# A change to a kernel

A Trainium2 kernel in raw Bass. Each change is traced through the code before it is run; then its result is given, and at the end why.

## The inputs

The reference program's inputs, by name, type and shape:

~~~text
L0_attn_x: float32 [2, 1024, 128]
L0_attn_w_qkv: float32 [384, 128]
L0_attn_w_out: float32 [128, 128]
L0_attn_b_out: float32 [128]
L0_ffn_Wg: float32 [128, 8]
L0_ffn_w1: float32 [128, 512]
L0_ffn_w2: float32 [512, 128]
L1_attn_in_proj_w: float32 [512, 128]
L1_attn_in_proj_b: float32 [512]
L1_attn_conv_w: float32 [256, 1, 4]
L1_attn_conv_b: float32 [256]
L1_attn_x_proj_w: float32 [40, 256]
L1_attn_dt_proj_w: float32 [256, 8]
L1_attn_dt_proj_b: float32 [256]
L1_attn_A_log: float32 [256, 16]
L1_attn_D_param: float32 [256]
L1_attn_out_proj_w: float32 [128, 256]
L1_attn_out_proj_b: float32 [128]
L1_ffn_w_up: float32 [512, 128]
L1_ffn_w_down: float32 [128, 512]
~~~

## The kernel

This version passes the check below. Parts that the changes do not touch are left out, as marked.

~~~python
from contextlib import ExitStack
import concourse.bass as bass
from concourse import mybir
F32 = mybir.dt.float32
BF16 = mybir.dt.bfloat16
ALU = mybir.AluOpType
ACT = mybir.ActivationFunctionType
AX = mybir.AxisListType
P = 128
CH = 512
TPC = CH // P
LN_EPS = 1e-5
RMS_EPS = 1e-8
F32_EPS = 1.1920928955078125e-07
MASKED = -1.0e30
def macaron_kernel(nc, x_in, w_qkvT, w_outT, b_out, Wg, w1, w2, in_wT, in_b, conv_w, conv_b,
                   xp_wT, dt_wT, dt_b, A_log, D_param, op_wT, op_b, upT, downT, out):
    B, L, D = x_in.shape
    T = B * L
    NT = T // P
    NC = T // CH
    TPB = L // P
    E = Wg.shape[1]
    DFF = w1.shape[1]
    KB = DFF // P
    H, HD, WIN = 16, 8, 64
    JG = 4
    HPG = H // JG
    DI = in_wT.shape[1] // 2
    HV = DI // P
    DC = conv_w.shape[1]
    NS = A_log.shape[1]
    RK = dt_wT.shape[0]
    KS3 = 3 * 2 * NS
    x_src = x_in.rearrange("b (t p) d -> p (b t) d", p=P)
    x_dst = out.rearrange("b (t p) d -> p (b t) d", p=P)
    with ExitStack() as ctx:
        def sb(name, shape, dt=F32):
            return ctx.enter_context(nc.sbuf_tensor(name, shape, dt))
        def sem(name):
            return ctx.enter_context(nc.semaphore(name))
        x = sb("x", [P, NT * D])
        wproj = sb("wproj", [P, 4 * P + 2 * DI])
        wqkv, wo, win = wproj[:, 0:3 * P], wproj[:, 3 * P:4 * P], wproj[:, 4 * P:]
        bo = sb("bo", [P, P])
        wg = sb("wg", [P, E])
        wmoe = sb("wmoe", [P, 2 * DFF])
        w1s, w2s = wmoe[:, 0:DFF], wmoe[:, DFF:].rearrange("p (k n) -> p k n", n=P)
        wup = sb("wup", [P, DFF])
        wdn = sb("wdn", [P, KB, P])
        bin_ = sb("bin_", [P, 2 * HV])
        cw = sb("cw", [P, HV, DC])
        cb = sb("cb", [P, HV])
        wx = sb("wx", [P, HV, KS3 + RK])
        wdt = sb("wdt", [P, DI])
        alog = sb("alog", [P, HV * NS])
        aneg = sb("aneg", [P, HV * NS])
        dpar = sb("dpar", [P, HV])
        wop = sb("wop", [P, HV, P])
        bop = sb("bop", [P, P])
        ident = sb("ident", [P, P])
        identb = sb("identb", [P, P], BF16)
# ... lines 63 to 69 stand in the diff
        zeros = sb("zeros", [P, TPC])
        lnpow = sb("lnpow", [P, 2 * TPC])
        carrier = sb("carrier", [P, 64])
        stats = sb("stats", [P, TPC, 6])
        mv = sb("mv", [P, TPC, 2])
        veps = sb("veps", [P, 2 * TPC])
        powers = sb("powers", [P, 2 * TPC])
        sd = sb("sd", [P, TPC])
        rr = sb("rr", [P, TPC])
        nscale = sb("nscale", [P, TPC])
        xnT = sb("xnT", [P, 2 * CH])
        xn, xT = xnT[:, 0:CH], xnT[:, CH:2 * CH]
        rows = sb("rows", [P, NS, L])
        crep, brep = rows[:, 0:12, :], rows[:, 12:16, :]
        shared = rows[:, :, :].rearrange("p n l -> p (n l)")
        def home(at, *dims):
            size = 1
            for d in dims:
                size *= d
            names = "abcd"[:len(dims)]
            flat = shared[:, at:at + size]
            if len(dims) == 1:
                return flat
            return flat.rearrange(f"p ({' '.join(names)}) -> p {' '.join(names)}", **dict(zip(names, dims)))
        hT = home(0, KB, CH)
        hsq = home(2048, KB, CH)
        aw = home(4096, DFF)
        ssum = home(7104, CH)
        top = sb("top", [P, TPC, 8])
        topd = sb("topd", [P, TPC, 8])
        tope = sb("tope", [P, TPC, 8])
        gz = sb("gz", [P, 8, TPC])
        g12 = sb("g12", [P, TPC, 2])
        gn = sb("gn", [P, TPC, 2])
        gs = sb("gs", [P, TPC])
        asum = sb("asum", [P, 2])
        thr = sb("thr", [P, 4])
        qraw = ssum
        qm = home(8192, HPG, T)
        mask1 = home(4608, P).bitcast(BF16).rearrange("p (f k) -> p f k", f=2)
        smax = sb("smax", [P, H])
        rden = sb("rden", [P, H])
        cx = sb("cx", [P, H, HD])
        cxT = sb("cxT", [P, P])
        xb = home(7680, 2, HV, DC - 1 + CH)
        cacc = [home(9744, HV, CH), home(10768, HV, CH)]
        u = sb("u", [P, HV, T])
        g = sb("g", [P, HV, T])
        s3 = [sb(f"s3{b}", [KS3, L], BF16) for b in range(2)]
        delta = sb("delta", [P, B * HV, L])
        va = home(4736, 2, 2 * TPC, H * (HD + 1)).rearrange("p c w (h e) -> p c w h e", e=HD + 1)
        ssub = g[:, 0, :].rearrange("p (j n) -> p j n", j=JG)
        pT = g[:, 1, :].rearrange("p (j n) -> p j n", j=JG)
        spare = delta[:, :, :].rearrange("p i l -> p (i l)")
        kT = spare[:, 0:B * (64 + L)].rearrange("p (b n) -> p b n", b=B)
        xw = spare[:, 2304:2304 + 2 * (64 + CH)].rearrange("p (c n) -> p c n", c=2)
        du = [sb(f"du{i}", [P, L]) for i in range(2)]
        dBu = [sb(f"dBu{i}", [P, L]) for i in range(3)]
        hst = [sb(f"hst{i}", [P, L]) for i in range(3)]
        hC = [sb(f"hC{i}", [P, L]) for i in range(4)]
        ysb = sb("ysb", [P, L])
        xdbc = [ysb, wmoe]
        c_dram = nc.dram_tensor("c_rows", [B, 2 * NS, L], F32, kind="Internal")
        bk01 = ctx.enter_context(nc.psum_tensor("bk01", [P, 1024], F32))
        bk2345 = ctx.enter_context(nc.psum_tensor("bk2345", [P, 2048], F32))
        bk23, bk45 = bk2345[:, 0:1024], bk2345[:, 1024:2048]
        bank = [bk01[:, 0:512], bk01[:, 512:1024], bk23[:, 0:512], bk23[:, 512:1024]]
        bk67 = ctx.enter_context(nc.psum_tensor("bk67", [P, 1024], F32))
        psT, bank5 = bk45[:, 0:512], bk45[:, 512:1024]
        psG, psQ = bk67[:, 0:512], bk67[:, 512:1024]
        psD = [psQ, bank5]
        w_in = sem("w_in")
        x_inp = [sem(f"x_inp{c}") for c in range(NC)]
        w_gate, w_up, w_down = sem("w_gate"), sem("w_up"), sem("w_down")
        set_pool = sem("set_pool")
        set_attn = sem("set_attn")
        set_ssm = sem("set_ssm")
        set_front = sem("set_front")
        set_pool_step = sem("set_pool_step")
        set_act = sem("set_act")
        set_dve = sem("set_dve")
        set_dve_step = sem("set_dve_step")
        out_done = sem("out_done")
        def layer_norm_semaphores(name, ternary=False):
            return {
                "stats": sem(name + "_stats"),
                "ln_step": sem(name + "_lnstep"),
                "nscale": sem(name + "_nscale") if ternary else None,
                "root": sem(name + "_root"),
                "xn": sem(name + "_xn"),
                "xpose": sem(name + "_xpose"),
            }
        class Ffn:
            def __init__(self, name, ternary, w_up, w_down, func):
                self.ternary, self.w_up, self.w_down, self.func = ternary, w_up, w_down, func
                self.ln = layer_norm_semaphores(name, ternary)
                self.xn, self.xpose = self.ln["xn"], self.ln["xpose"]
                self.xT = sem(name + "_xT")
                self.up = sem(name + "_up")
                self.h = sem(name + "_h")
                self.gstep = sem(name + "_gstep")
                self.down = sem(name + "_down")
                self.xupd = sem(name + "_xupd")
                if ternary:
                    self.hsq = sem(name + "_hsq")
                    self.sq = sem(name + "_sq")
                    self.ssum = sem(name + "_ssum")
                    self.ssq = sem(name + "_ssq")
                    self.gsum = sem(name + "_gsum")
                    self.rms = sem(name + "_rms")
                else:
                    self.logit = sem(name + "_logit")
                    self.topd = sem(name + "_topd")
                    self.tope = sem(name + "_tope")
                    self.scale = sem(name + "_scale")
        moe0 = Ffn("moe0", False, w1s, w2s, ACT.Relu)
        moe1 = Ffn("moe1", False, w1s, w2s, ACT.Relu)
        ter0 = Ffn("ter0", True, wup, wdn, ACT.Gelu)
        ter1 = Ffn("ter1", True, wup, wdn, ACT.Gelu)
        at = {k: sem("at_" + k) for k in (
            "full", "free", "qm", "bias", "s", "max", "sub", "p", "pt", "pts", "pv", "rden", "cx", "cxt", "cxs", "op", "xupd")} | layer_norm_semaphores("at")
# ... lines 191 to 197 stand in the diff
        b_rep = [sem(f"b_rep{q}") for q in range(2)]
        def xs(tok0, n):
            return x[:, bass.ds(tok0, n)]
        carried = [0]
        def carry_wait_vector():
            carried[0] += 1
            nc.vector.tensor_copy(carrier[:, carried[0]:carried[0] + 1], half[:, 0:1])
        def stepper(eng, s, base):
            count = [0]
            def link(ins):
                count[0] += 1
                ins.then_inc(s, 1)
                eng.wait_ge(s, base + count[0])
            return link
        LN_DVE = {False: 1, True: 4}
        def ln_stats(dve, r, idx, tok0, nt, ternary):
            link = stepper(dve, r["ln_step"], idx * LN_DVE[ternary])
            for i in range(nt):
                last = nc.vector.bn_stats(stats[:, i, :], xs(tok0 + i * D, D))
            link(last)
            carry_wait_vector()
            for i in range(nt):
                last = nc.vector.bn_aggr(mv[:, i, :], stats[:, i, :])
            last.then_inc(r["stats"], 1)
        def ln_apply(dve, r, idx, tok0, nt, ternary):
            dve.wait_ge(r["root"], 2 * idx + 2)
            scale = powers[:, 0:nt]
            if ternary:
                link = stepper(dve, r["ln_step"], idx * LN_DVE[ternary] + 1)
                link(nc.vector.tensor_tensor(rr[:, 0:nt], powers[:, TPC:TPC + nt], powers[:, 0:nt], ALU.mult))
                carry_wait_vector()
                nc.vector.tensor_scalar(rr[:, 0:nt], rr[:, 0:nt], RMS_EPS, None, ALU.add).then_inc(r["ln_step"], 1)
                dve.wait_ge(r["ln_step"], idx * LN_DVE[ternary] + 3)
                nc.vector.reciprocal(sd[:, 0:nt], rr[:, 0:nt]).then_inc(r["ln_step"], 1)
                dve.wait_ge(r["ln_step"], idx * LN_DVE[ternary] + 4)
                scale = nscale[:, 0:nt]
                nc.vector.tensor_tensor(scale, powers[:, 0:nt], sd[:, 0:nt], ALU.mult).then_inc(r["nscale"], 1)
                dve.wait_ge(r["nscale"], idx + 1)
            if not isinstance(idx, int) or idx > 0:
                dve.wait_ge(r["xpose"], idx)
            for i in range(nt):
                last = nc.vector.tensor_scalar(xn[:, i * D:(i + 1) * D], xs(tok0 + i * D, D), mv[:, i, 0:1],
                                               scale[:, i:i + 1], ALU.subtract, ALU.mult)
            last.then_inc(r["xn"], 1)
        def ln_pool(pool, r, idx, nt, ternary):
            pool.wait_ge(r["stats"], idx + 1)
            last = nc.gpsimd.tensor_tensor(veps[:, 0:nt], mv[:, 0:nt, 1], lneps[:, 0:nt], ALU.add)
            n = nt
            if ternary:
                last = nc.gpsimd.tensor_tensor(veps[:, TPC:2 * TPC], mv[:, :, 1], zeros[:, 0:TPC], ALU.add)
                n = 2 * TPC
            last.then_inc(r["root"], 1)
            pool.wait_ge(r["root"], 2 * idx + 1)
            nc.gpsimd.tensor_tensor(powers[:, 0:n], veps[:, 0:n], lnpow[:, 0:n], ALU.pow).then_inc(r["root"], 1)
        class Norm:
            def __init__(self, r, ternary, ready, before):
                self.r, self.ternary, self.ready, self.before = r, ternary, ready, before
            def first(self, dve, c):
                dve.wait_ge(*self.ready(c))
                ln_stats(dve, self.r, c, c * CH, TPC, self.ternary)
            def second(self, dve, c):
                if c == 0 and self.before:
                    dve.wait_ge(*self.before)
                ln_apply(dve, self.r, c, c * CH, TPC, self.ternary)
            def root(self, pool, c):
                ln_pool(pool, self.r, c, TPC, self.ternary)
        n_moe0 = Norm(moe0.ln, False, lambda c: (x_inp[c], 16), None)
        n_at = Norm(at, False, lambda c: (moe0.xupd, c + 1), (moe0.xpose, NC))
        n_moe1 = Norm(moe1.ln, False, lambda c: (at["xupd"], TPC * (c + 1)), (at["xpose"], NC))
        n_ter0 = Norm(ter0.ln, True, lambda c: (moe1.xupd, c + 1), (moe1.xpose, NC))
        n_m1 = Norm(m1, False, lambda c: (ter0.xupd, c + 1), (ter0.xpose, NC))
        n_ter1 = Norm(ter1.ln, True, lambda c: (m2["xupd"], c + 1), (m1["xpose"], NC))
# ... lines 270 to 273 left out
        def advance(dve, n, following, c):
            if c + 1 < NC:
                n.second(dve, c + 1)
            elif following:
# ... lines 278 to 280 left out
            elif following:
                following.first(dve, c + 2 - NC)
        def advance_two(dve, n, following, c):
# ... lines 284 to 288 left out
            elif following:
# ... lines 290 to 292 left out
            elif following:
                following.first(dve, c + 3 - NC)
        def ffn_vector(dve, f, n, following, between=None, begun=False):
            def gate(c):
# ... lines 297 to 309 left out
                link(nc.vector.tensor_tensor(g12[:, :, :], tope[:, :, 0:2],
                                             gz[:, 1, :].rearrange("p (i o) -> p i o", o=1).to_broadcast([P, TPC, 2]),
                                             ALU.mult))
                link(nc.vector.tensor_tensor(gz[:, 2, :], g12[:, :, 0], g12[:, :, 1], ALU.add))
                link(nc.vector.tensor_scalar(gz[:, 3, :], gz[:, 2, :], F32_EPS, 2.0, ALU.max, ALU.mult))
                link(nc.vector.reciprocal(gz[:, 4, :], gz[:, 3, :]))
                link(nc.vector.tensor_tensor(gn[:, :, :], g12[:, :, :],
                                             gz[:, 4, :].rearrange("p (i o) -> p i o", o=1).to_broadcast([P, TPC, 2]),
                                             ALU.mult))
                nc.vector.tensor_tensor(gs[:, :], gn[:, :, 0], gn[:, :, 1], ALU.add).then_inc(f.scale, 1)
            def mean_square(c):
                dve.wait_ge(f.ssq, c + 1)
                nc.vector.tensor_scalar(gz[:, 0, :], psG[:, 0:TPC], 1.0 / DFF, None, ALU.mult).then_inc(f.gsum, 1)
            def rms(c):
                link = stepper(dve, f.gstep, c * 2)
                dve.wait_ge(f.rms, c + 1)
                link(nc.vector.tensor_scalar(gz[:, 2, :], gz[:, 1, :], RMS_EPS, 2.0, ALU.add, ALU.mult))
                link(nc.vector.reciprocal(gs[:, :], gz[:, 2, :]))
            def update(c):
                dve.wait_ge(f.down, c + 1)
                if not f.ternary:
                    dve.wait_ge(f.scale, c + 1)
                for i in range(TPC):
                    at_ = c * CH + i * D
                    last = nc.vector.scalar_tensor_tensor(out=xs(at_, D), in0=psD[c % 2][:, i * D:(i + 1) * D],
                                                          scalar=gs[:, i:i + 1], in1=xs(at_, D),
                                                          op0=ALU.mult, op1=ALU.add)
                last.then_inc(f.xupd, 1)
            for c in range(NC):
# ... lines 339 to 344 left out
                elif begun and c == 0:
# ... lines 346 to 366 left out
        def transposes(pe, r, xT_s, idx, before=None):
# ... lines 368 to 370 left out
            elif before:
                pe.wait_ge(*before)
            for i in range(TPC):
                last = nc.tensor.transpose(psT[:, i * P:(i + 1) * P], xn[:, i * P:(i + 1) * P], ident[:, :])
# ... lines 375 to 381 left out
        def down_block(pe, f, c, k):
            pe.wait_ge(f.h, c * KB + k + 1)
            for i in range(TPC):
                last = nc.tensor.matmul(psD[c % 2][:, i * P:(i + 1) * P], hT[:, k, i * P:(i + 1) * P],
                                        f.w_down[:, k, :], start=(k == 0 and i == 0), stop=(k == KB - 1),
                                        skip_group_check=True)
            return last
        def ffn_tensor(pe, f, following, psG_free, psD_free, ahead=None, begun=False):
# ... lines 390 to 409 left out
            def down(c):
                if c > 1:
                    pe.wait_ge(f.xupd, c - 1)
                elif psD_free:
# ... lines 414 to 421 left out
            def token_sums(c):
# ... lines 423 to 425 left out
                elif psG_free:
# ... lines 427 to 431 left out
            for c in range(int(begun), NC):
# ... lines 433 to 437 left out
                elif following:
# ... lines 439 to 452 left out
        def ffn_scalar(act, f, following, begun=False):
            if f.ternary:
                nc.scalar.preload_act_table(f.func)
            for c in range(NC):
# ... lines 457 to 466 left out
                elif following:
# ... lines 468 to 475 left out
        def attn_bias(pool, c):
# ... lines 477 to 479 left out
            nc.gpsimd.tensor_tensor(chunk, chunk, bo[:, :].rearrange("p (o d) -> p o d", o=1).to_broadcast([P, TPC, D]),
                                    ALU.add).then_inc(at["bias"], 1)
        def attn_queries(pool, c):
            pool.wait_ge(at["free"], 5 * c + 2)
            for a in range(HPG):
                last = nc.gpsimd.tensor_tensor(qm[:, a, c * CH:(c + 1) * CH], qraw[:, :],
                                               qmask[:, a:a + 1].to_broadcast([P, CH]), ALU.mult)
            last.then_inc(at["qm"], 1)
        def attn_vector(dve):
# ... lines 489 to 499 left out
            def context(t):
# ... lines 501 to 505 left out
                nc.vector.tensor_tensor(cx[:, :, :], psO[:, :, 0:HD],
                                        rden[:, :].rearrange("p (h o) -> p h o", o=1).to_broadcast([P, H, HD]),
                                        ALU.mult).then_inc(at["cx"], 1)
            def update(t):
                dve.wait_ge(at["op"], t + 1)
                dve.wait_ge(at["bias"], t // TPC + 1)
                nc.vector.tensor_tensor(xs(t * D, D), psP, xs(t * D, D), ALU.add).then_inc(at["xupd"], 1)
# ... lines 513 to 539 left out
        def transpose_first(pe):
            pe.wait_ge(at["xn"], 1)
            pe.wait_ge(moe0.xT, NC)
            for i in range(TPC):
                last = nc.tensor.transpose(psT[:, i * P:(i + 1) * P], xn[:, i * P:(i + 1) * P], ident[:, :])
# ... lines 545 to 549 left out
        def attn_first(pe):
            pe.wait_ge(w_in, 16 * len(loads))
            pe.wait_ge(moe0.xupd, NC - 1)
# ... lines 553 to 557 left out
        def attn_tensor(pe):
            def transpose_x(c):
                pe.wait_ge(at["xn"], c + 1)
                pe.wait_ge(at["free"], 5 * c)
                for i in range(TPC):
                    last = nc.tensor.transpose(psQ[:, i * P:(i + 1) * P], xn[:, i * P:(i + 1) * P], ident[:, :])
# ... lines 564 to 572 left out
            def project_v(c, p):
                if c == 0 and p == 1:
                    pe.wait_ge(moe0.xupd, NC)
# ... lines 576 to 582 left out
            def mask_scores(t, j):
# ... lines 584 to 586 left out
                nc.tensor.matmul(bank[j][:, :].rearrange("p (a k) -> p a k", a=HPG), identb[:, :],
                                 mask1[:, first:first + 1, :].to_broadcast([P, HPG, P]),
                                 start=True, stop=False, skip_group_check=True)
            def scores(t):
# ... lines 591 to 594 left out
                for a in range(HPG):
                    for s in range(2):
                        for j in range(JG):
                            last = nc.tensor.matmul(bank[j][64 * s:64 * s + 64, a * P:(a + 1) * P],
                                                    qm[32 * j:32 * j + 32, a, t * P + 64 * s:t * P + 64 * s + 64],
                                                    kT[32 * j:32 * j + 32, b, r * P + 64 * s:r * P + 64 * s + P],
                                                    start=False, stop=True, skip_group_check=True)
                last.then_inc(at["s"], 1)
            def prob_t(t, j):
# ... lines 604 to 606 left out
                elif j == 1:
                    pe.wait_ge(at["free"], 5)
                for a in range(HPG):
                    last = nc.tensor.transpose(psPT[j % 2][:, a * P:(a + 1) * P], ssub[:, j, a * P:(a + 1) * P],
                                               ident[:, :])
                last.then_inc(at["pt"], 1)
            def values(t, j):
                pe.wait_ge(at["pts"], t * JG + j + 1)
                if j == 0:
                    c, i = t // TPC, t % TPC
                    pe.wait_ge(at["free"], 5 * c + 4 + i // 2)
                    if t > 0:
                        pe.wait_ge(at["xupd"], t)
# ... lines 620 to 626 left out
            def expert_transposes():
                pe.wait_ge(moe1.xn, 1)
                pe.wait_ge(at["free"], 5 * NC)
                for i in range(TPC):
                    last = nc.tensor.transpose(psQ[:, i * P:(i + 1) * P], xn[:, i * P:(i + 1) * P], ident[:, :])
# ... lines 632 to 642 left out
            def context_t(t):
                pe.wait_ge(at["cx"], t + 1)
                nc.tensor.transpose(psX, cx[:, :, :].rearrange("p h e -> p (h e)"), ident[:, :]).then_inc(at["cxt"], 1)
# ... lines 646 to 706 left out
        def attn_scalar(act):
            def take_x(c):
                if c % (NC // B) > 0:
# ... lines 710 to 713 left out
            def take_q(c):
                act.wait_ge(at["full"], 4 * c + 1)
                if c == 0:
                    for a in range(HPG):
                        last = nc.scalar.activation(qm[:, a, 0:CH], psQ, ACT.Copy, scale=qmask[:, a:a + 1])
# ... lines 719 to 723 left out
            def take_k(c):
                act.wait_ge(at["full"], 4 * c + 2)
                b, r = c // (NC // B), c % (NC // B)
# ... lines 727 to 750 left out
            for t in range(NT):
# ... lines 752 to 781 left out
                if t == 0:
                    act.wait_ge(w_in, 16 * len(loads))
                    nc.scalar.activation(aneg[:, :], alog[:, :], ACT.Exp).then_inc(set_act, 1)
# ... lines 785 to 790 left out
        CPB = L // CH
        PROJ = 2 * HV
        xp_of = [bk67, bk01]
        def conv_chunk(dve, c, r, norm=None):
# ... lines 795 to 797 left out
            for k in range(1, DC):
                for h in range(HV):
                    last = nc.vector.scalar_tensor_tensor(out=acc[:, h, :], in0=xb[:, r, h, k:k + CH],
                                                          scalar=cw[:, h, k:k + 1], in1=acc[:, h, :],
                                                          op0=ALU.mult, op1=ALU.add)
# ... lines 803 to 826 left out
        def x_proj(pe, b, r, heads=range(HV)):
# ... lines 828 to 830 left out
            for h in heads:
                last = nc.tensor.matmul(xp_of[b][0:KS3 + RK, r * CH:(r + 1) * CH], wx[:, h, :],
                                        u[:, h, b * L + r * CH:b * L + (r + 1) * CH],
                                        start=(h == 0), stop=(h == HV - 1), skip_group_check=True)
            if r == CPB - 1:
                last.then_inc(m2["xp"], 1)
# ... lines 837 to 842 left out
        def take_conv_in(act, c):
# ... lines 844 to 848 left out
            for h in range(HV):
# ... lines 850 to 852 left out
                nc.scalar.activation(xb[:, r, h, DC - 1:], bank[h][:, :], ACT.Identity,
                                     bias=bin_[:, h:h + 1]).then_inc(m1["xb"], 1)
        def take_tap(act, c):
# ... lines 856 to 858 left out
            for h in range(HV):
                last = nc.scalar.activation(cacc[c % 2][:, h, :], xb[:, c % CPB, h, 0:CH], ACT.Identity,
                                            scale=cw[:, h, 0:1], bias=cb[:, h:h + 1])
            last.then_inc(m1["tap"], 1)
        def take_gate(act, c):
            for h in range(HV):
                act.wait_ge(m1["proj"], c * PROJ + HV + h + 1)
                nc.scalar.activation(g[:, h, bass.ds(c * CH, CH)], bank[HV + h][:, :], ACT.Silu,
                                     bias=bin_[:, HV + h:HV + h + 1]).then_inc(m1["g"], 1)
# ... lines 868 to 872 left out
        def take_xdbc(act, b):
            act.wait_ge(m2["xp"], b + 1)
            act.wait_ge(set_xdbc, 1)
            nc.scalar.copy(xdbc[b][0:KS3 + RK, :], xp_of[b][0:KS3 + RK, :]).then_inc(m2["xdbc"], 1)
# ... lines 877 to 888 left out
        UNITS = [(b, h) for b in range(B) for h in range(HV)]
        STEPS = len(UNITS) * NS
        dA = [bk45, bk67]
        z_of = [bk45, bk23, bk23, bk23]
        def on_pool(k):
            return k % 4 == 3 and (k % NS < NS - 1 or k // NS in (0, len(UNITS) - 1))
        def pooled(k):
            return sum(on_pool(e) for e in range(k))
        def ssm2_vector(dve):
            def spread_times_du(k):
                if on_pool(k):
                    return
                dve.wait_ge(m2["B"], k + 1 - pooled(k))
                if k < NS:
                    dve.wait_ge(m2["du0"], 1)
                else:
                    dve.wait_ge(m2["du"], k // NS)
                if k >= 3:
                    dve.wait_ge(m2["scan"], k - 2)
                nc.vector.tensor_tensor(dBu[k % 3][:, :], bk23[:, :], du[k // NS % 2][:, :], ALU.mult
                                        ).then_inc(m2["dBu"], 1)
            dve.wait_ge(m2["rest"], 1)
            nc.vector.tensor_copy(s3[0][0:4 * NS, :], xp_of[0][0:4 * NS, :]).then_inc(m2["mid"], 1)
            dve.wait_ge(m2["rest"], 2)
            nc.vector.tensor_copy(s3[0][0:2 * NS, :], xp_of[0][0:2 * NS, :]).then_inc(m2["s3"], 1)
            dve.wait_ge(m2["delta"], 1)
            nc.vector.tensor_tensor(du[0][:, :], delta[:, 0, :], u[:, 0, 0:L], ALU.mult).then_inc(m2["du0"], 1)
            spread_times_du(0)
            for k in range(STEPS):
# ... lines 918 to 920 left out
                if on_pool(k):
                    dve.wait_ge(m2["dBup"], pooled(k + 1))
                else:
                    dve.wait_ge(m2["dBu"], k + 1 - pooled(k + 1))
                dve.wait_ge(m2["dA"], k + 1)
                if k >= 3:
                    dve.wait_ge(m2["hC"], k - 2)
                nc.vector.tensor_tensor_scan(hst[k % 3][:, :], dA[k % 2][:, :], dBu[k % 3][:, :], 0.0,
                                             ALU.mult, ALU.add).then_inc(m2["scan"], 1)
                if k < 2:
                    spread_times_du(k + 1)
            dve.wait_ge(m2["scan"], STEPS)
            for k in range(STEPS - 2, STEPS):
                dve.wait_ge(c_rep[k // 4 % 3], 16 * (k // 12 + 1))
                dve.wait_ge(m2["sum"], k - 3)
                nc.vector.tensor_tensor(hC[k % 4][:, :], hst[k % 3][:, :], crep[:, k % 12, :], ALU.mult
                                        ).then_inc(m2["hClast"], 1)
            def out_add(c):
                b, r = c // CPB, c % CPB
                dve.wait_ge(m2["op"], c + 1)
                dve.wait_ge(m2["bias"], b + 1)
                nc.vector.tensor_tensor(xs(c * CH, CH), dA[b][:, r * CH:(r + 1) * CH], xs(c * CH, CH), ALU.add
                                        ).then_inc(m2["xupd"], 1)
            out_add(0)
            n_ter1.first(dve, 0)
            dve.wait_ge(m2["sum"], STEPS)
            last_b, last_h = UNITS[-1]
            nc.vector.tensor_tensor(g[:, last_h, last_b * L:(last_b + 1) * L], bk01[:, :],
                                    g[:, last_h, last_b * L:(last_b + 1) * L], ALU.mult).then_inc(m2["yg"], 1)
# ... lines 950 to 954 left out
        def ssm2_pool(pool):
            def out_bias(b):
                batch = x[:, b * L:(b + 1) * L].rearrange("p (t d) -> p t d", d=D)
                nc.gpsimd.tensor_tensor(batch, batch, bop[:, :].rearrange("p (o d) -> p o d", o=1).to_broadcast([P, TPB, D]),
                                        ALU.add).then_inc(m2["bias"], 1)
            def delta_u(i):
                b, h = UNITS[i]
                pool.wait_ge(m2["delta"], i + 1)
                if i >= 2:
                    pool.wait_ge(m2["dBu"], (i - 1) * NS - pooled((i - 1) * NS))
                    pool.wait_ge(m2["dBup"], pooled((i - 1) * NS))
                nc.gpsimd.tensor_tensor(du[i % 2][:, :], delta[:, i, :], u[:, h, b * L:(b + 1) * L], ALU.mult
                                        ).then_inc(m2["du"], 1)
            def gate(i):
                b, h = UNITS[i]
                pool.wait_ge(m2["y"], i + 1)
                nc.gpsimd.tensor_tensor(g[:, h, b * L:(b + 1) * L], ysb[:, :], g[:, h, b * L:(b + 1) * L], ALU.mult
                                        ).then_inc(m2["yg"], 1)
            def spread_times_du(k):
                n = k % NS
                pool.wait_ge(b_rep[n // 8], 16 * (UNITS[k // NS][0] + 1))
                if k < NS:
                    pool.wait_ge(m2["du0"], 1)
                else:
                    pool.wait_ge(m2["du"], k // NS)
                if k >= 3:
                    pool.wait_ge(m2["scan"], k - 2)
                nc.gpsimd.tensor_tensor(dBu[k % 3][:, :], brep[:, n // 4, :], du[k // NS % 2][:, :], ALU.mult
                                        ).then_inc(m2["dBup"], 1)
            pool.wait_ge(m1["conv"], NC)
            for b in range(B):
                out_bias(b)
            for k in range(STEPS):
                i, n = k // NS, k % NS
                if k + 2 < STEPS and on_pool(k + 2):
                    spread_times_du(k + 2)
                if k == STEPS - 2:
                    break
                pool.wait_ge(m2["scan"], k + 1)
                pool.wait_ge(c_rep[k // 4 % 3], 16 * (k // 12 + 1))
                if k >= 4:
                    pool.wait_ge(m2["sum"], k - 3)
                nc.gpsimd.tensor_tensor(hC[k % 4][:, :], hst[k % 3][:, :], crep[:, k % 12, :], ALU.mult
                                        ).then_inc(m2["hC"], 1)
                if i > 0 and n == 6:
                    gate(i - 1)
                if i < len(UNITS) - 1 and n == 12:
                    delta_u(i + 1)
        def ssm2_tensor(pe):
            def dt_proj(i):
                b, h = UNITS[i]
                pe.wait_ge(m2["xdbc"], b + 1)
                if i == 0:
                    pe.wait_ge(m1["xT"], NC)
                else:
                    k = 4 * i + 3
                    pe.wait_ge(m2["dBu"], k - pooled(k))
                for r in range(CPB):
                    last = nc.tensor.matmul(z_of[i][:, r * CH:(r + 1) * CH],
                                            wdt[KS3:KS3 + RK + 1, h * P:(h + 1) * P],
                                            xdbc[b][KS3:KS3 + RK + 1, r * CH:(r + 1) * CH], start=True, stop=True)
                last.then_inc(m2["dt"], 1)
            def take_off(b, n, part):
                pe.wait_ge(part, b + 1)
                for r in range(CPB):
                    last = nc.tensor.matmul(xp_of[b][0:n, r * CH:(r + 1) * CH], minusb[0:n, 0:n],
                                            s3[b][0:n, r * CH:(r + 1) * CH], start=False, stop=True,
                                            skip_group_check=True)
                last.then_inc(m2["rest"], 1)
            x_proj(pe, 0, 0)
            x_proj(pe, 0, 1)
            dt_proj(0)
            take_off(0, 4 * NS, m2["hi"])
            x_proj(pe, 1, 0, [0])
            take_off(0, 2 * NS, m2["mid"])
            x_proj(pe, 1, 0, [1])
            def spread_B(k):
                if on_pool(k):
                    return
                b = UNITS[k // NS][0]
                if k > 0:
                    pe.wait_ge(m2["dBu"], k - pooled(k))
                if k == 0:
                    pe.wait_ge(m1["g"], NC * HV)
                elif k in (8, 12, 16):
                    pe.wait_ge(m2["zc"], k // 4 - 1)
                pe.wait_ge(m2["s3"], b + 1)
                for r in range(CPB):
# ... lines 1043 to 1065 stand in the diff
                i, n = k // NS, k % NS
                spread_B(k)
                if k == 1:
                    x_proj(pe, 1, 1)
                if k == 4:
                    take_off(1, 4 * NS, m2["hi"])
                    take_off(1, 2 * NS, m2["mid"])
                if k in (7, 11, 15):
                    dt_proj(k // 4)
                if k in (8, 12, 16):
# ... lines 1076 to 1085 stand in the diff
                pe.wait_ge(m2["yg"], (b + 1) * HV)
                for t in range(r * TPC, (r + 1) * TPC):
                    for h in range(HV):
                        last = nc.tensor.matmul(dA[b][:, t * P:(t + 1) * P],
                                                g[:, h, b * L + t * P:b * L + (t + 1) * P], wop[:, h, :],
                                                start=(t % TPC == 0 and h == 0), stop=(h == HV - 1),
                                                skip_group_check=True)
                last.then_inc(m2["op"], 1)
            for k in range(STEPS - LAG, STEPS):
                if k == STEPS - 3:
                    out_proj(0)
                add_state(k)
            out_proj(1)
            out_proj(2)
            transposes(pe, ter1.ln, ter1.xT, 0)
            out_proj(3)
        def ssm2_scalar(act):
            def take_hi(b):
                nc.scalar.copy(s3[b][:, :], xp_of[b][0:KS3, :]).then_inc(m2["hi"], 1)
            def take_mid(b):
                act.wait_ge(m2["rest"], 2 * b + 1)
                nc.scalar.copy(s3[b][0:4 * NS, :], xp_of[b][0:4 * NS, :]).then_inc(m2["mid"], 1)
            def take_lo(b):
                act.wait_ge(m2["rest"], 2 * b + 2)
                nc.scalar.copy(s3[b][0:2 * NS, :], xp_of[b][0:2 * NS, :]).then_inc(m2["s3"], 1)
            def take_z(i):
                act.wait_ge(m2["dt"], i + 1)
                nc.scalar.copy(delta[:, i, :], z_of[i][:, :]).then_inc(m2["zc"], 1)
            def softplus(i):
                if i == 0:
                    act.wait_ge(m2["dt"], 1)
                    z = z_of[0]
                else:
                    act.wait_ge(m2["zc"], i)
                    z = delta[:, i, :]
                nc.scalar.activation(delta[:, i, :], z[:, :], ACT.Softplus).then_inc(m2["delta"], 1)
            def take_sum(i):
                act.wait_ge(m2["sum"], NS * (i + 1))
                if i > 0:
                    act.wait_ge(m2["yg"], i)
                else:
# ... lines 1127 to 1132 stand in the diff
                act.wait_ge(m2["delta"], i + 1)
                if k >= 2:
                    act.wait_ge(m2["scan"], k - 1)
                elif k == 1:
                    act.wait_ge(m2["s3"], 1)
                nc.scalar.activation(dA[k % 2][:, :], delta[:, i, :], ACT.Exp,
                                     scale=aneg[:, h * NS + n:h * NS + n + 1]).then_inc(m2["dA"], 1)
            take_hi(0)
            take_u(act, NC - 1)
            nc.scalar.preload_act_table(ACT.Softplus)
            softplus(0)
            nc.scalar.preload_act_table(ACT.Exp)
            decay(0)
            for k in range(1, STEPS):
                i, n = k // NS, k % NS
                decay(k)
                if k == 1:
                    take_xdbc(act, 1)
                if k == 2:
                    take_hi(1)
                if k == 3:
# ... lines 1154 to 1163 stand in the diff
                        softplus(1)
                        softplus(2)
                    else:
                        softplus(3)
                    nc.scalar.preload_act_table(ACT.Exp)
        def magnitudes(dve):
            dve.wait_ge(w_in, 16 * len(loads))
            link = stepper(dve, set_dve_step, 0)
            nc.vector.tensor_reduce(asum[:, 0:1], wup[:, :], AX.X, ALU.add, apply_absolute_value=True)
            link(nc.vector.tensor_reduce(asum[:, 1:2], wdn[:, :, :], AX.XY, ALU.add, apply_absolute_value=True))
        def thresholds(dve):
            link = stepper(dve, set_dve_step, 1)
            nc.vector.tensor_scalar(thr[:, 0:2], psG[:, 64:66], 0.5 / (DFF * D), None, ALU.mult)
            link(nc.vector.tensor_scalar(thr[:, 2:4], psG[:, 64:66], -0.5 / (DFF * D), None, ALU.mult))
        def ternary_weights(dve, i):
            link = stepper(dve, set_dve_step, 2 + 3 * i)
            w = (wup[:, :], wdn[:, :, :].rearrange("p k n -> p (k n)"))[i]
            link(nc.vector.tensor_scalar(aw[:, :], w, thr[:, i:i + 1], None, ALU.is_gt))
            link(nc.vector.scalar_tensor_tensor(out=w, in0=w, scalar=thr[:, 2 + i:3 + i], in1=aw[:, :],
                                                op0=ALU.is_lt, op1=ALU.subtract))
# ... lines 1184 to 1193 stand in the diff
            (win[:, :], in_wT), (bin_[:, :], in_b),
            (cw[:, :, :], conv_w.rearrange("(h p) k -> p h k", p=P)), (cb[:, :], conv_b),
            (wdt[KS3:KS3 + RK, :], dt_wT), (wdt[KS3 + RK:KS3 + RK + 1, :], dt_b.rearrange("(o n) -> o n", o=1)),
            (alog[:, :].rearrange("p (h n) -> p h n", h=HV), A_log.rearrange("(h p) n -> p h n", p=P)),
            (dpar[:, :], D_param),
            (wop[:, :, :], op_wT.rearrange("(h p) n -> p h n", p=P)), (bop[:, :], op_b.rearrange("(o n) -> o n", o=1).to_broadcast([P, P])),
        ]
        xpv = xp_wT.rearrange("(h p) n -> p h n", p=P)
        for r in range(3):
            loads.append((wx[:, :, r * 2 * NS:(r + 1) * 2 * NS], xpv[:, :, RK:RK + 2 * NS]))
        loads.append((wx[:, :, KS3:KS3 + RK], xpv[:, :, 0:RK]))
        block = ctx.enter_context(nc.Block())
        @block.sync
        def _(sp):
            for c in range(NC):
                sp.dma_start(x[:, c * CH:(c + 1) * CH].rearrange("p (t d) -> p t d", d=D),
                             x_src[:, c * TPC:(c + 1) * TPC, :]).then_inc(x_inp[c], 16)
            for dst, src in loads:
                sp.dma_start(dst, src).then_inc(w_in, 16)
            def rows_out(b):
                sp.wait_ge(m2["xdbc"], b + 1)
                sp.dma_start(c_dram[b], xdbc[b][4 * NS:6 * NS, :]).then_inc(c_out[b], 16)
            rows_out(0)
            for q in range(STEPS // 4):
                i = q // 4
                b = UNITS[i][0]
                if q == 0:
                    sp.wait_ge(c_out[0], 16)
                if q == 1:
                    sp.wait_ge(m1["u"], NC)
                if q == 3:
                    rows_out(1)
                if i == HV and q % 4 == 0:
                    sp.wait_ge(c_out[1], 16)
                if q >= 3:
                    sp.wait_ge(m2["hC"], 4 * (q - 3) + 4)
                group = c_dram[b, NS + q % 4 * 4:NS + q % 4 * 4 + 4, :].rearrange("(o n) l -> o n l", o=1)
                sp.dma_start(crep[:, q % 3 * 4:q % 3 * 4 + 4, :], group.to_broadcast([P, 4, L])).then_inc(c_rep[q % 3], 16)
                if i % HV == 0 and q % 2 == 0 and q % 4 < 4:
                    half_ = q % 4 // 2
                    if b > 0:
                        sp.wait_ge(m2["dBup"], pooled((i - 1) * NS + 8 * half_ + 8))
                    group = c_dram[b, 0:NS, :].rearrange("(o n e) l -> o n e l", o=1, e=4)[:, 2 * half_:2 * half_ + 2, 3, :]
                    sp.dma_start(brep[:, 2 * half_:2 * half_ + 2, :], group.to_broadcast([P, 2, L])).then_inc(b_rep[half_], 16)
            for c in range(NC):
                sp.wait_ge(ter1.xupd, c + 1)
                sp.dma_start(x_dst[:, c * TPC:(c + 1) * TPC, :],
                             x[:, c * CH:(c + 1) * CH].rearrange("p (t d) -> p t d", d=D)).then_inc(out_done, 16)
            sp.wait_ge(out_done, 16 * NC)
        @block.gpsimd
        def _(pool):
            link = stepper(pool, set_pool_step, 0)
            def select(t, op, fill, base, pattern, mult):
                link(nc.gpsimd.affine_select(out=t, in_=t, compare_op=op, fill=fill, base=base, pattern=pattern,
                                             channel_multiplier=mult))
            link(nc.gpsimd.memset(lnpow[:, 0:TPC], -0.5))
            link(nc.gpsimd.memset(lnpow[:, TPC:], 0.5))
            link(nc.gpsimd.memset(half[:, :], 0.5))
            link(nc.gpsimd.memset(lneps[:, :], LN_EPS))
            link(nc.gpsimd.memset(zeros[:, :], 0.0))
            link(nc.gpsimd.memset(ident[:, :], 0.0))
            select(ident[:, :], ALU.not_equal, 1.0, 0, [[-1, P]], 1)
            nc.gpsimd.memset(ones[:, :], 1.0).then_inc(set_pool, 1)
            for c in range(NC):
                n_moe0.root(pool, c)
# ... lines 1259 to 1277 left out
            link(nc.gpsimd.memset(xdbc[0][:, :], 1.0))
# ... lines 1279 to 1298 left out
            nc.gpsimd.memset(xdbc[1][:, :], 1.0).then_inc(set_xdbc, 1)
# ... lines 1300 to 1318 left out
        def _(act):
# ... lines 1320 to 1332 left out
            copy_xT(act, ter1.ln, ter1.xT, 0, (m2["delta"], len(UNITS)))
# ... lines 1334 to 1346 left out
        def _(pe):
            pe.wait_ge(set_pool, 1)
            for r in range(3):
                nc.tensor.matmul(bank[r % 4][:, :].rearrange("p (a k) -> p a k", a=TPC), ident[:, :],
                                 ident[:, :].rearrange("p (o k) -> p o k", o=1).to_broadcast([P, TPC, P]),
# ... lines 1352 to 1355 left out
            ffn_tensor(pe, moe1, lambda pe: transposes(pe, ter0.ln, ter0.xT, 0, (moe1.xT, NC)), (at["xupd"], NT), None,
                       begun=True)
            pe.wait_ge(set_dve_step, 8)
            ffn_tensor(pe, ter0, lambda pe: transposes(pe, m1, m1["xT"], 0, (ter0.xT, NC)), (moe1.topd, NC),
                       lambda c: (moe1.xupd, c + 3), lambda pe: in_proj(pe, 0))
            pe.wait_ge(set_ssm, 1)
            ssm1_tensor(pe)
            pe.wait_ge(set_dve, 1)
            ssm2_tensor(pe)
            ffn_tensor(pe, ter1, None, (m2["xupd"], NC), lambda c: (m2["xupd"], NC))
# ... lines 1366 to 1396 left out
~~~

## The check

Each version is built for the chip and then run in the instruction-level simulator with its race detector on. The run must end, and the outputs must be finite and agree with the reference within bounds. A version can fail by a data race, a semaphore race, a deadlock, NaN or inf, wrong values, a read of memory that it has not written, or a refusal by the build. The simulator fills memory that was never written with NaN and refuses most reads of bytes that still belong to an earlier tile.

## Change 1, to the kernel above

~~~diff
--- before.py
+++ after.py
@@ -63,7 +63,6 @@
         ones = sb("ones", [P, P])
         qmask = sb("qmask", [P, HPG])
         sel = sb("sel", [KS3, NS, P], BF16)
-        diagD = sb("diagD", [P, HV, P])
         minusb = sb("minusb", [4 * NS, 4 * NS], BF16)
         half = sb("half", [P, H])
         lneps = sb("lneps", [P, TPC])
@@ -191,7 +190,7 @@
         m1 = {k: sem("m1_" + k) for k in (
             "xT", "proj", "xb", "tap", "cstep", "conv", "u", "g")} | layer_norm_semaphores("m1")
         m2 = {k: sem("m2_" + k) for k in (
-            "xp", "xdbc", "hi", "rest", "mid", "s3", "dt", "delta", "zc", "du0", "du", "B", "dBu", "dBup", "dA", "scan", "hC", "sum", "y", "yg", "op", "xupd", "bias", "hClast")}
+            "xp", "xdbc", "hi", "rest", "mid", "s3", "dt", "delta", "zc", "du0", "du", "B", "dBu", "dBup", "dA", "scan", "hC", "seed", "sum", "y", "yg", "op", "xupd", "bias", "hClast")}
         c_out = [sem(f"c_out{b}") for b in range(B)]
         set_xdbc = sem("set_xdbc")
         c_rep = [sem(f"c_rep{q}") for q in range(3)]
@@ -1043,23 +1042,16 @@
                     last = nc.tensor.matmul(bk23[:, r * CH:(r + 1) * CH], sel[:, k % NS, :],
                                             s3[b][:, r * CH:(r + 1) * CH], start=True, stop=True)
                 last.then_inc(m2["B"], 1)
-            def add_skip(i, r):
-                b, h = UNITS[i]
-                nc.tensor.matmul(bk01[:, r * CH:(r + 1) * CH], diagD[:, h, :],
-                                 u[:, h, b * L + r * CH:b * L + (r + 1) * CH],
-                                 start=False, stop=False, skip_group_check=True)
             def add_state(k):
                 if k >= STEPS - 2:
                     pe.wait_ge(m2["hClast"], k - STEPS + 3)
                 else:
                     pe.wait_ge(m2["hC"], k + 1)
-                if k == 0:
-                    pe.wait_ge(m2["s3"], B)
-                elif k % NS == 0:
-                    pe.wait_ge(m2["y"], k // NS)
+                if k % NS == 0:
+                    pe.wait_ge(m2["seed"], k // NS + 1)
                 for r in range(CPB):
                     last = nc.tensor.matmul(bk01[:, r * CH:(r + 1) * CH], ident[:, :], hC[k % 4][:, r * CH:(r + 1) * CH],
-                                            start=(k % NS == 0), stop=(k % NS == NS - 1), skip_group_check=True)
+                                            start=False, stop=(k % NS == NS - 1), skip_group_check=True)
                 last.then_inc(m2["sum"], 1)
             LAG = 5
             for k in range(STEPS):
@@ -1076,10 +1068,6 @@
                     add_state(k - LAG - 1)
                 if k >= LAG and k not in (7, 11, 15):
                     add_state(k - LAG)
-                if n == (7 if i > 0 else 13):
-                    add_skip(i, 0)
-                if n == (11 if i > 0 else 15):
-                    add_skip(i, 1)
             def out_proj(c):
                 b, r = c // CPB, c % CPB
                 pe.wait_ge(m2["scan"], STEPS - 1 + b)
@@ -1127,6 +1115,10 @@
                     act.wait_ge(m2["dt"], HV)
                     act.wait_ge(c_out[0], 16)
                 nc.scalar.copy(ysb[:, :], bk01[:, :]).then_inc(m2["y"], 1)
+            def seed_sum(i):
+                b, h = UNITS[i]
+                nc.scalar.activation(bk01[:, :], u[:, h, b * L:(b + 1) * L], ACT.Copy, scale=dpar[:, h:h + 1]
+                                     ).then_inc(m2["seed"], 1)
             def decay(k):
                 i, n = k // NS, k % NS
                 h = UNITS[i][1]
@@ -1154,10 +1146,12 @@
                     take_mid(1)
                 if k == 4:
                     take_lo(1)
+                    seed_sum(0)
                 if k in (6, 10, 14):
                     take_z((k + 2) // 4 - 1)
                 if i > 0 and n == 4:
                     take_sum(i - 1)
+                    seed_sum(i)
                 if k in (12, NS + 12):
                     nc.scalar.preload_act_table(ACT.Softplus)
                     if k == 12:
@@ -1184,10 +1178,7 @@
             link(nc.vector.tensor_scalar(w, w, -1.0, None, ALU.mult))
         def scan_weights(dve):
             dve.wait_ge(set_act, 1)
-            nc.vector.tensor_scalar(aneg[:, :], aneg[:, :], -1.0, None, ALU.mult)
-            for h in range(HV):
-                last = nc.vector.tensor_scalar(diagD[:, h, :], ident[:, :], dpar[:, h:h + 1], None, ALU.mult)
-            last.then_inc(set_dve, 1)
+            nc.vector.tensor_scalar(aneg[:, :], aneg[:, :], -1.0, None, ALU.mult).then_inc(set_dve, 1)
         loads = [
             (wqkv[:, :], w_qkvT), (wo[:, :], w_outT), (bo[:, :], b_out.rearrange("(o n) -> o n", o=1).to_broadcast([P, P])),
             (wup[:, :], upT), (wdn[:, :, :], downT.rearrange("(k p) n -> p k n", p=P)),
~~~

### Trace

1. The diff, hunk by hunk.
- Hunk 1 drops the SBUF tensor `diagD`, [P, HV, P].
- Hunk 2 adds the semaphore `m2["seed"]`.
- Hunk 3 drops `add_skip`. In `add_state` the waits on `s3` and `y` give way to a wait on `seed`, and `start=(k % NS == 0)` becomes `start=False`. It touches bk01, which is banks 0 and 1.
- Hunk 4 drops the two `add_skip` calls.
- Hunk 5 adds `seed_sum(i)`, a ScalarE write of all of bk01 from `u` and `dpar`.
- Hunk 6 calls it at k == 4 and after each `take_sum(i - 1)`.
- Hunk 7 moves the `set_dve` increment onto the `aneg` op.

2. Names and counts. `diagD` was used in `add_skip` and `scan_weights`, and both uses are gone. SBUF shrinks. The printed semaphores, counted roughly, stay below the 256 on the core, of which some are reserved, so one more likely fits. PE's wait `pe.wait_ge(set_dve, 1)` is still met, now on completion of the `aneg` negation, the only result left in that function.

3. Legality of the new op. `nc.scalar.activation(bk01[:, :], u[...], ACT.Copy, scale=dpar[:, h:h + 1])` has fp32 in SBUF, fp32 out in PSUM and a [P,1] scale. The form matches `take_q`, which uses `ACT.Copy` with `scale=qmask[:, a:a + 1]`. A ScalarE write spanning two banks also occurs in `decay`, whose `dA[k % 2]` is 1024 columns. L is 1024, as the bk01 reads show.

4. Who writes the inputs first? `dpar` is in `loads`, and ScalarE executes `act.wait_ge(w_in, 16 * len(loads))` at t == 0 of attention, long before. `u` is written by `take_u`, apparently on ScalarE, so a same-engine read needs an ordering. `seed_sum(0)` follows `take_lo(1)`, which waits `rest` >= 4. Those increments come from `take_off(1, ...)` on PE at k == 4, after `x_proj(pe, 1, 1)` at k == 1, which reads the last chunk of `u`. The wait inside `x_proj` is in left-out lines. As PE reads `u` there, its completion is the ordering point, and every later unit is further on.

5. Does the seed land while bk01 is still xp_of[1]? Readers are `take_xdbc(1)` at k=1, `take_hi(1)` at k=2, `take_mid(1)` at k=3 and `take_lo(1)` at k=4, all on ScalarE and all issued earlier. PE writers are `x_proj(1, ...)` and two `take_off(1, ...)`, and `rest` reaches 4 only with the last. The Trainium skill's PSUM page calls the ScalarE queue strict FIFO, so the earlier reads precede the seed's write. The DVE copies of `s3[0]` read xp_of[0], which is bk67.

6. Later units. At k=20, i=1: `take_sum(0)` waits `sum` >= 16, so add_state(0..15) is complete, then reads bk01. `seed_sum(1)` writes next on the same engine, then increments `seed` to 2. add_state(16) waits `seed` >= 2. Is the take_sum read ordered before PE's write, with the `y` wait gone? The seed is behind it in the same FIFO and overwrites the same bytes, so its completion covers the read. For i=3, at k=52, `sum` >= 48 and `seed` becomes 4. DVE's final read of bk01 waits `sum` >= STEPS and nothing seeds after it.

7. Deadlock? add_state(0) is issued at PE k=5 and waits `seed` 1. ScalarE gives it at k=4 after `take_lo(1)`, whose `rest` comes from PE k=4, before k=5. The removed `s3 >= B` wait had the same producer. For unit 1, add_state(15) is at PE k=20, since 20-5=15, and add_state(16) at k=21; `seed` 2 needs only `sum` 16. Pool's hC(20) needs `sum` 17, which comes after hC(16), issued earlier. PE's spread_B(21) precedes add_state(16) and waits on `dBu`, no later than before. At k in (8, 12, 16) the pairs are add_state(2),(3), then (6),(7), then (10),(11), in order, because 7, 11 and 15 skip one. No cycle forms.

8. The accumulate bits: with `start=False`, does add_state(0) add to the seed or overwrite it? The skill's PSUM page says ScalarE writes leave the bits alone, and recommends zero as the only seed safe either way, so the bits must be known set. The last matmuls on banks 0 and 1 are `x_proj(1, r)` with `start=(h == 0)`, 512 columns in each bank, then `take_off` with `start=False`. No later `start=True` in `ssm2_tensor` hits bk01, as `dt_proj` uses bk45 and bk23, `spread_B` uses bk23 and `out_proj` uses the decay banks.

9. Rows of that x_proj: KS3 + RK. The split `crep` 0:12 and `brep` 12:16 of `rows` gives NS=16, so KS3=96, and `wdt[KS3:KS3 + RK + 1]` must fit 128, so M is 97 to 127. Four quadrants are cleared. Are rows M..127 left with clear bits, so that add_state(0) drops the seed there? The same page states the bit is per quadrant and column, set on the inactive partitions of a written quadrant too. So all 128 partitions accumulate. What lies in those rows is not stale, because the seed covers every partition. A simulator that cleared by quadrant but set by element would lose the D term of the first unit in those rows; nothing shown says it does.

10. Values. Before, the sum was ident·hC plus diag(D)·u; now it starts at D·u and adds 16 states. `b, h = UNITS[i]` picks the same `u` slice and `dpar` column. Units 1 to 3 find bits set by the preceding add_state calls on all 128 rows and 1024 columns. Each seed overwrites the old sum after it is copied out, so nothing carries over.

11. Bank conflicts. While ScalarE seeds bk01, PE may run spread_B on bk23, and DVE reads bk23 and the decay banks. None is bank 0 or 1.

12. Weighing. The riskiest access is the non-zero ScalarE seed under `start=False`. It closes through x_proj's `start=(h == 0)` over all four quadrants and full columns, with `take_lo(1)` ahead of the seed and `pe.wait_ge(m2["seed"], k // NS + 1)` behind it. The remaining doubt is how the simulator treats the rows above KS3 + RK, which would give wrong values. The forecast is a pass.

Verdict before the run: it passes the check (chance of passing: 71 in 100).

### Result

The version failed with a data race.

~~~text
RaceCondition: Single-core race (core 0)
WRITE(bk01) without proper synchronization with prior op READ(bk01) which is Activation instruction #309, but this WRITE is only synchronized with Activation instructions through #307.
Prior Instruction I-1460 : ACT TensorCopy wait:S[m2_rest]>=4 out=[dt.bfloat16@s31_set:[[1024, 32], [1, 1024]]] in=[dt.float32@bk01_set:[[1024, 32], [1, 1024]]]  update:S[m2_s3]++1
Current Instruction I-1461 : ACT Activation out=[dt.float32@bk01_set:[[1024, 128], [1, 1024]]] in=[dt.float32@u_set:[[4096, 128], [1, 1024]], 0, dt.float32@dpar_set:[[2, 128], [1, 1]], 0] func=ActivationFunctionType.Copy  update:S[m2_seed]++1
~~~

## Trying a fix

The WRITE is #310's seed, instruction I-1461, `seed_sum(0)`; the prior READ is Activation #309, I-1460, the copy in `take_lo(1)`. That copy's wait `m2_rest>=4` orders it after `take_off(1, ...)`, but its own completion is announced by its increment of `m2["s3"]`, and the seed waits on nothing. ScalarE is therefore known finished only through #307. Step 5 took issue order for completion. Hunk 6's call `seed_sum(0)`, with the bare write of hunk 5, set this off. Step 6 repeats the slip: `seed_sum(i)` overwrites bk01 straight after `take_sum(i - 1)` reads it, whose completion is `m2["y"]` reaching i. A repair can wait `s3` >= B, DVE's increment plus `take_lo(1)`'s, for unit 0 and `y` >= i afterwards. Inside `seed_sum` one place serves all four units; PE waits would not order this write.

~~~diff
--- before.py
+++ after.py
@@ -1118,4 +1118,8 @@
             def seed_sum(i):
                 b, h = UNITS[i]
+                if i == 0:
+                    act.wait_ge(m2["s3"], B)
+                else:
+                    act.wait_ge(m2["y"], i)
                 nc.scalar.activation(bk01[:, :], u[:, h, b * L:(b + 1) * L], ACT.Copy, scale=dpar[:, h:h + 1]
                                      ).then_inc(m2["seed"], 1)
~~~

Both waits need only increments from earlier work: `s3` reaches 2 after DVE's copy and `take_lo(1)`, `y` reaches i after `take_sum(i - 1)`, so no cycle forms. PE's wait on `seed` then covers the ScalarE reads too. No later increment of `s3` exists, and the next of `y` follows its wait. The main remaining risk is hidden so far: whether unit 0's seed is accumulated onto in the rows above KS3 + RK, which x_proj did not write. Chance of passing: 76 in 100.

The patched version passed the check.

The pass confirms that the race is gone and that the waits do not deadlock; the patched version was not run on a chip. The patch cures the order at both read and write pairs and keeps the whole change. The `y` wait had no run of its own. In "#310's seed" the number is inferred: the message gives none for the WRITE.

## Why change 1 failed

The message decides it: for the check, issue order on ScalarE does not order a write after an earlier read. Before the change PE wrote bk01 next, behind `s3` >= B or `y`. On a chip the harm is unclear: the Trainium skill's Vector page measures stale same-engine reads after writes and its ScalarE page says back-to-back ACTIVATEs overlap, but neither result is a write after a read.

The trace in hindsight. Step 5 went wrong. It listed the right reader and writer, then closed with "The Trainium skill's PSUM page calls the ScalarE queue strict FIFO, so the earlier reads precede the seed's write." Strict FIFO speaks of queue order; that the earlier read had completed was assumed. Step 6 repeats it in the words "The seed is behind it in the same FIFO and overwrites the same bytes". Step 12's "`take_lo(1)` ahead of the seed" rests on the same assumption, and so does step 10's "Each seed overwrites the old sum after it is copied out".

The printed code shows the gap: `seed_sum` begins with no wait, while hunk 3 deletes exactly the waits on `s3` and `y`. Step 7 treated the lost `s3` wait as a deadlock question only. `stepper`, which waits after each op on its own engine, was a further sign.

The doubt in step 9 about seeding under `start=False` belongs to the patched version too, and its run met the bounds.

To carry over. When a change puts the next write of a buffer on the engine that last read it, check that the write is ordered after that read's completion, by a wait on the read's own semaphore, by another wait that implies it or by an explicit drain of that engine; strict queue order on ScalarE did not satisfy the checker.
